# A change to a kernel

A Trainium2 kernel in raw Bass. Each change is traced through the code before it is run; then its result is given, and at the end why.

## The inputs

From the reference program:

~~~python
kernel_name = 'mk_flamingo_gated_d2_seqx_r4_8abd23'
~~~

The reference program's inputs, by name, type and shape:

~~~text
x: float32 [4, 1024, 256]
ctx_1024: float32 [4, 77, 256]
mask_BxS2_bk0: bool [4, 77]
g_xattn: float32 [2]
g_ffn: float32 [2]
L0_xattn_Wq: float32 [256, 256]
L0_xattn_bq: float32 [256]
L0_xattn_Wk: float32 [256, 256]
L0_xattn_bk: float32 [256]
L0_xattn_Wv: float32 [256, 256]
L0_xattn_bv: float32 [256]
L0_xattn_Wo: float32 [256, 256]
L0_xattn_bo: float32 [256]
L0_ffn_router_weight: float32 [8, 256]
L0_ffn_gate_up_proj: float32 [8, 256, 256]
L0_ffn_down_proj: float32 [8, 256, 128]
L0_ffn_shared_gate_w: float32 [512, 256]
L0_ffn_shared_up_w: float32 [512, 256]
L0_ffn_shared_down_w: float32 [256, 512]
L0_ffn_shared_expert_gate_w: float32 [1, 256]
L1_xattn_W_Q: float32 [256, 1024]
L1_xattn_W_K: float32 [256, 1024]
L1_xattn_W_V: float32 [256, 1024]
L1_xattn_W_O: float32 [1024, 256]
L1_ffn_gate_w: float32 [32, 256]
L1_ffn_w_gate_up: float32 [32, 256, 256]
L1_ffn_w_down: float32 [32, 128, 256]
L1_ffn_shared_w_gate_up: float32 [256, 256]
L1_ffn_shared_w_down: float32 [128, 256]
~~~

## The kernel

This version passes the check below. Parts that the changes do not touch are left out, as marked.

~~~python
from contextlib import ExitStack
import numpy as np
import concourse.bass as bass
from concourse import mybir
ALU = mybir.AluOpType
ACT = mybir.ActivationFunctionType
AX = mybir.AxisListType
F32 = mybir.dt.float32
BF16 = mybir.dt.bfloat16
I32 = mybir.dt.int32
P = 128
B, L, D = 4, 1024, 256
S = 77
T = B * L
TILES = T // P
CHUNK = 512
CT = CHUNK // P
CHUNKS = T // CHUNK
KD = D // P
BS = B * S
TOPK = 13
WROW = L + S - 1
E0, UNITS = 8, 12
R0 = E0 + 1
H1, DK = 16, 64
HS = H1 * S
EPS = 1e-5
E1, K1, CAP = 32, 4, 256
SLOTS = E1 * CAP
ROW = 260
NEG = -3.0e38
SENTINEL = 3.3e38
MASKED = -1.0e30
FAR = 1.0e6
def want(eng, sem, value):
    if isinstance(value, int) and value <= 0:
        return
    eng.wait_ge(sem, value)
def wait_apart(eng, sem, value, passed):
    if isinstance(value, int):
        want(eng, sem, value)
    else:
        eng.wait_ge(sem, value)
        eng.sem_inc(passed, 1)
# ... lines 45 to 47 left out
        self.eng, self.sem, self.base, self.i, self.local = eng, sem, 0, None, 0
# ... lines 49 to 64 left out
def build(nc, io):
    root = ExitStack()
    with root:
        def sem(name):
            return root.enter_context(nc.semaphore(name))
        def sb(name, shape, dt=F32, at=root):
            return at.enter_context(nc.sbuf_tensor(name, shape, dt))
        bank = root.enter_context(nc.psum_tensor("bank", [P, 8, 512], F32))
        x = sb("x_res", [P, TILES, D])
        ident = sb("ident", [P, P])
# ... lines 75 to 87 left out
        passed, passed_pool, passed_pe = sem("passed"), sem("passed_pool"), sem("passed_pe")
# ... lines 89 to 94 left out
        st_d = nc.dram_tensor("st_d", (B, S, 2 * L), F32, kind="Internal").ap()
        w_d = nc.dram_tensor("w_d", (B, WROW), F32, kind="Internal").ap()
        wqk_d = nc.dram_tensor("wqk_d", (B, D, HS), F32, kind="Internal").ap()
        vwo_d = nc.dram_tensor("vwo_d", (B, HS, D), F32, kind="Internal").ap()
        slots_d = nc.dram_tensor("slots_d", (SLOTS, ROW), F32, kind="Internal").ap()
        y_d = nc.dram_tensor("y_d", (T * K1, D), F32, kind="Internal").ap()
# ... lines 101 to 213 left out
                def _(pool):
                    pool.memset(ident[:], 0.0).then_inc(ident_zero, 1)
                    pool.memset(neghalf[:], -0.5).then_inc(consts_ready, 1)
                    pool.memset(signs[:, 0:3], 1.0).then_inc(consts_ready, 1)
                    pool.memset(signs[:, 3:4], -1.0).then_inc(consts_ready, 1)
                    pool.wait_ge(ident_zero, 1)
                    pool.affine_select(out=ident[:], in_=ident[:], compare_op=ALU.not_equal, fill=1.0, base=0,
                                       pattern=[[-1, P]], channel_multiplier=1).then_inc(ident_ready, 1)
                    pool.wait_ge(consts_ready, 3)
                    for c in range(CHUNKS):
                        ln_rstd_job(pool, c, c % 2)
# ... lines 225 to 457 left out
        with two:
# ... lines 459 to 476 left out
            CR = 2
# ... lines 478 to 480 left out
            QB = CHUNKS
# ... lines 482 to 492 left out
            with nc.Block() as block:
                @block.sync
                def _(sp):
                    sp.wait_ge(z_done, 1)
                    over = slots_d.rearrange("(p r) w -> p r w", p=P)
                    R = SLOTS // P
                    sp.dma_start(over, bass.AP(zrow[:].tensor, 0, [[ROW, P], [0, R], [1, ROW]])).then_inc(cleared, 16)
                    over = y_d.rearrange("(p r) w -> p r w", p=P)
                    R = T * K1 // P
                    for half in range(2):
                        sp.dma_start(over[:, half * R // 2:(half + 1) * R // 2, :],
                                     bass.AP(zrow[:].tensor, 0, [[ROW, P], [0, R // 2], [1, D]])).then_inc(cleared, 16)
                    sp.dma_start(mask_u[:], io["mask"].rearrange("b s -> (b s)").rearrange("(a n) -> a n", a=1))\
                      .then_inc(mask_in, 16)
                    sp.wait_ge(mt_ones, 1)
                    for c in range(2):
                        sp.dma_start(mt[0:S, c, :], bass.AP(w_d.tensor, c * CHUNK, [[1, S], [1, CHUNK]])).then_inc(mt_in[c], 16)
                    with sp.Fori(0, CHUNKS // 2 - 1) as i:
                        for par in range(2):
                            sp.wait_ge(ap_mm, 2 * i + (par + 1))
                            rows = bass.AP(w_d.tensor, par * CHUNK, [[WROW, B], [1, S], [1, CHUNK]])
                            sp.dma_start(mt[0:S, par, :], rows[bass.ds(i + 1, 1), :, :]).then_inc(mt_in[par], 16)
                    for par in range(2):
                        sp.wait_ge(mt_in[par], 16 * (CHUNKS // 2))
                    sp.wait_ge(cleared, 48)
                @block.gpsimd
                def _(pool):
                    pool.memset(zrow[:], 0.0).then_inc(z_zero, 1)
                    pool.memset(onerow[:], 1.0).then_inc(mask_done, 1)
                    pool.wait_ge(z_zero, 1)
                    pool.memset(zrow[:, D:D + 1].bitcast(I32), int(FAR)).then_inc(z_done, 1)
                    pool.wait_ge(mask_in, 16)
                    for b in range(B):
                        pool.tensor_scalar(mrow[:, b, :].rearrange("p (h s) -> p h s", h=H1),
                                           mask_u[:, b * S:(b + 1) * S].rearrange("p (a s) -> p a s", a=1)
                                           .broadcast_to([1, H1, S]), MASKED, None, ALU.mult).then_inc(mask_done, 1)
                    with pool.Fori(0, CHUNKS // 2) as i:
                        for par in range(2):
                            ln_rstd_job(pool, 2 * i + (QB + par), par)
# ... lines 532 to 567 left out
                    def route(c, par):
                        dve.wait_ge(lg_mm, c + 1)
                        dve.tensor_copy(lg[:, par, :, :], bank[:, 0, 0:CT * R0].rearrange("p (t e) -> p t e", e=R0))\
                           .then_inc(lg_out, 1)
                        wait_apart(dve, lg_out, c + 1, passed)
                        for t in range(CT):
                            last = dve.max(v8[:, par, t, :], lg[:, par, t, 0:E0])
                        step(last)
                        dve.tensor_tensor(z[:, par, 0, :], v8[:, par, :, 0], v8[:, par, :, 1], ALU.subtract)
                        dve.tensor_copy(z[:, par, 1, :], lg[:, par, :, E0]).then_inc(z_ready, 1)
                        step(dve.memset(v8[:, par, :, 2:8], SENTINEL))
                        for t in range(CT):
                            last = dve.match_replace(taken[:, par, t, :], v8[:, par, t, :], lg[:, par, t, 0:E0], NEG)
                        step(last)
# ... lines 582 to 684 left out
        three = ExitStack()
        with three:
            JC = -(-HS // P)
            JL = HS - (JC - 1) * P
            SPLIT = [(0, 6), (6, 5), (11, 5)]
# ... lines 690 to 693 left out
            wr1 = sb("wr1", [P, KD, E1], at=three)
            tri = sb("tri", [P, P], BF16, at=three)
            allone = sb("allone", [P, P], BF16, at=three)
# ... lines 697 to 706 left out
            xa = sb("xa", [P, 2, D], at=three)
            xaT = sb("xaT", [P, 2, KD, P], at=three)
            rows = sb("rows", [P, 2, K1, ROW], at=three)
            xbT = sb("xbT", [P, 2, KD, P], at=three)
            att = sb("att", [P, 2, HS], at=three)
            attT = sb("attT", [P, 2, JC, P], at=three)
            mx = sb("mx", [P, 2, H1], at=three)
            den = sb("den", [P, 2, 2, H1], at=three)
            lg1 = sb("lg1", [P, 2, E1], at=three)
            t8 = sb("t8", [P, 2, 8], at=three)
# ... lines 717 to 720 left out
            mselb = sb("mselb", [P, 2, E1], BF16, at=three)
            cum = sb("cum", [P, 2, E1], BF16, at=three)
# ... lines 723 to 734 left out
            w3_in, wqk_in, vwo_in = sem("w3_in"), sem("wqk_in"), sem("vwo_in")
            c3, c3_zero = sem("consts3"), sem("consts3_zero")
            a_xn, a_T, a_xT = sem("a_xn"), sem("a_T"), sem("a_xT")
            e_mm, sub_done, exp_done, den_ready, att_ready = (sem("e_mm"), sem("sub_done"), sem("exp_done"),
                                                              sem("den_ready"), sem("att_ready"))
            at_T, at_out, av_mm, av_added = sem("at_T"), sem("at_out"), sem("av_mm"), sem("av_added")
            b_xn, b_T, b_xT = sem("b_xn"), sem("b_T"), sem("b_xT")
            r_mm, r_out, ngm_ready, ew_ready, msel_ready = (sem("r_mm"), sem("r_out"), sem("ngm_ready"),
                                                            sem("ew_ready"), sem("msel_ready"))
            gu_mm, thg_ready, actS_ready, sd_mm, sd_added = (sem("gu_mm"), sem("thg_ready"), sem("actS_ready"),
                                                             sem("sd_mm"), sem("sd_added"))
            pos_mm, pos_read, place_ready = sem("pos_mm"), sem("pos_read"), sem("place_ready")
            sent = [sem("sent0"), sem("sent1")]
            d3 = sem("dve_steps_3")
            def steps_pipelined(eng, first, step_fn, chain=None, per=0):
                first()
                def run(n, par):
                    step_fn(n, par, n < TILES, 1 <= n <= TILES, 2 <= n < TILES + 2, 3 <= n)
                for n in range(4):
                    run(n, n % 2)
                rounds = (TILES - 6) // 2
                with eng.Fori(0, rounds) as i:
                    if chain:
                        chain.enter(i, per)
                    for par in range(2):
                        step_fn(2 * i + (4 + par), par, True, True, True, True)
                if chain:
                    chain.leave(rounds)
                for n in range(TILES - 2, TILES + 3):
                    run(n, n % 2)
            def tile(n):
                return x[:, bass.ds(n, 1), :].rearrange("p a n -> p (a n)")
            def ln_stats_tile(dve, s, n, par):
                r = ln[s]
                dve.bn_stats(r["bst"][:, par, :], tile(n)).then_inc(r["summed"], 1)
                wait_apart(dve, r["summed"], n + 1, passed)
                dve.bn_aggr(r["mv"][:, par, :], r["bst"][:, par, :]).then_inc(r["stats"], 1)
# ... lines 772 to 778 left out
            with nc.Block() as block:
                @block.sync
                def _(sp):
                    sp.dma_start(sgu[:], io["sgu1"].rearrange("(k p) n -> p k n", p=P)).then_inc(w3_in, 16)
                    sp.dma_start(sdn[:], io["sd1"]).then_inc(w3_in, 16)
                    sp.dma_start(wr1[:], io["wr1"].rearrange("(k p) n -> p k n", p=P)).then_inc(w3_in, 16)
                    for b in range(B):
                        if b >= 2:
                            sp.wait_ge(e_mm, 8 * (b - 1))
                        sp.dma_start(wqk[:, b % 2, :, :], wqk_d[b].rearrange("(k p) n -> p k n", p=P)).then_inc(wqk_in, 16)
                        sp.wait_ge(wqk_in, 16 * (b + 1))
                        if b >= 2:
                            sp.wait_ge(av_mm, 8 * (b - 1))
                        sp.dma_start(vwo[:, b % 2, 0:JC - 1, :],
                                     vwo_d[b, 0:(JC - 1) * P, :].rearrange("(j p) n -> p j n", p=P)).then_inc(vwo_in, 16)
                        sp.dma_start(vwo[0:JL, b % 2, JC - 1, :], vwo_d[b, (JC - 1) * P:HS, :]).then_inc(vwo_in, 16)
                        sp.wait_ge(vwo_in, 32 * (b + 1))
                    sp.wait_ge(w3_in, 48)
                @block.gpsimd
                def _(pool):
                    def first():
                        pool.memset(tri[:], 1.0).then_inc(c3_zero, 1)
                        pool.memset(allone[:], 1.0).then_inc(c3, 1)
                        pool.memset(onesf[:], 1.0).then_inc(c3, 1)
                        pool.memset(cum[:, 0, :], 0.0).then_inc(c3, 1)
                        pool.memset(rows[:], 0.0).then_inc(c3, 1)
                        for k in range(K1):
                            pool.memset(kth[:, k, :], 1.0 + k).then_inc(c3, 1)
                        pool.iota(outrow[:], pattern=[[K1 * P, TILES], [1, K1]], base=0, channel_multiplier=K1).then_inc(c3, 1)
                        pool.iota(ebase[:], pattern=[[CAP, E1]], base=0, channel_multiplier=0,
                                  allow_small_or_imprecise_dtypes=True).then_inc(c3, 1)
                        pool.wait_ge(c3_zero, 1)
                        pool.affine_select(out=tri[:], in_=tri[:], compare_op=ALU.is_gt, fill=0.0, base=0,
                                           pattern=[[1, P]], channel_multiplier=-1).then_inc(c3, 1)
                        for n in range(2):
                            ln_rstd_tile(pool, "a", n, n)
                    def step(n, par, scores, values, route, dispatch):
                        if route:
                            ln_rstd_tile(pool, "b", n - 2, par)
                        if dispatch:
                            wait_apart(pool, place_ready, n - 2, passed_pool)
                            for k in range(K1):
                                pool.indirect_dma_start(
                                    slots_d, bass.IndirectOffsetOnAxis(ap=place[:, 1 - par, k:k + 1], axis=0),
                                    rows[:, 1 - par, k, :], None, bounds_check=SLOTS - 1, oob_is_err=False)\
                                    .then_inc(sent[1 - par], 16)
                        if scores:
                            pool.wait_ge(den_ready, n + 1)
                            pool.tensor_tensor(att[:, par, :].rearrange("p (h s) -> p h s", h=H1),
                                               att[:, par, :].rearrange("p (h s) -> p h s", h=H1),
                                               den[:, par, 1, :].rearrange("p (h a) -> p h a", a=1)
                                               .broadcast_to([P, H1, S]), ALU.mult).then_inc(att_ready, 1)
                            if not isinstance(n, int) or n + 2 < TILES:
                                ln_rstd_tile(pool, "a", n + 2, par)
                    steps_pipelined(pool, first, step)
                    for par in range(2):
                        pool.wait_ge(sent[par], 16 * K1 * TILES // 2)
                @block.scalar
                def _(act):
                    def evict_a(n, par):
                        act.wait_ge(a_T, n + 1)
                        want(act, e_mm, n - 1)
                        act.activation(xaT[:, par, :, :].rearrange("p k t -> p (k t)"), bank[:, 6, 0:D], ACT.Copy)\
                           .then_inc(a_xT, 1)
                    def step(n, par, scores, values, route, dispatch):
                        if values:
                            for g in range(2):
                                act.wait_ge(at_T, 3 * n + (g - 2))
                                want(act, av_mm, n - 2)
                                act.activation(attT[:, 1 - par, 4 * g:4 * g + 4, :].rearrange("p j t -> p (j t)"),
                                               bank[:, 3 + g, :], ACT.Copy).then_inc(at_out, 1)
                        if scores:
                            act.wait_ge(sub_done, n + 1)
                            act.activation(att[:, par, :], att[:, par, :], ACT.Exp).then_inc(exp_done, 1)
                        if route:
                            act.wait_ge(b_T, n - 1)
                            want(act, gu_mm, n - 3)
                            act.activation(xbT[:, par, :, :].rearrange("p k t -> p (k t)"), bank[:, 6, 0:D], ACT.Copy)\
                               .then_inc(b_xT, 1)
                        if values:
                            act.wait_ge(at_T, 3 * n)
                            act.activation(attT[:, 1 - par, 8, :], bank[:, 3, 0:P], ACT.Copy)
                            act.activation(attT[0:JL, 1 - par, 9, :], bank[0:JL, 3, P:2 * P], ACT.Copy).then_inc(at_out, 1)
                        if route:
                            act.wait_ge(gu_mm, n - 1)
                            want(act, actS_ready, n - 3)
                            act.activation(thg[:, par, :], bank[:, 7, 0:P], ACT.Tanh, scale=0.5).then_inc(thg_ready, 1)
                            act.wait_ge(ngm_ready, n - 1)
                            act.activation(ew[:, par, :], lg1[:, par, :], ACT.Exp, bias=ngm[:, par, :]).then_inc(ew_ready, 1)
                        if scores and (not isinstance(n, int) or n + 1 < TILES):
                            evict_a(n + 1, 1 - par)
                    steps_pipelined(act, lambda: evict_a(0, 0), step)
                @block.vector
                def _(dve):
                    chain = Chain(dve, d3, passed)
                    def norm_a(n, par):
                        dve.wait_ge(ln["a"]["ready"], n + 1)
                        want(dve, a_T, n - 1)
                        dve.tensor_scalar(xa[:, par, :], tile(n), ln["a"]["mv"][:, par, 0:1], ln["a"]["rstd"][:, par, :],
                                          ALU.subtract, ALU.mult).then_inc(a_xn, 1)
                    def stats_a(n, par):
                        if n is not None:
                            wait_apart(dve, a_xn, n - 1, passed)
                            ln_stats_tile(dve, "a", n, par)
                    def softmax(n, par):
                        dve.wait_ge(e_mm, n + 1)
                        want(dve, at_T, 3 * n - 3)
                        for a, (h, count) in enumerate(SPLIT):
                            e = bank[:, a, 0:count * S].rearrange("p (h s) -> p h s", s=S)
                            last = dve.tensor_reduce(mx[:, par, h:h + count], e, AX.X, ALU.max)
                        chain(last)
                        for a, (h, count) in enumerate(SPLIT):
                            e = bank[:, a, 0:count * S].rearrange("p (h s) -> p h s", s=S)
                            m = mx[:, par, h:h + count].rearrange("p (h a) -> p h a", a=1).broadcast_to([P, count, S])
                            last = dve.tensor_tensor(att[:, par, h * S:(h + count) * S].rearrange("p (h s) -> p h s", s=S),
                                                     e, m, ALU.subtract)
                        last.then_inc(sub_done, 1)
                    def denominators(n, par):
                        dve.wait_ge(exp_done, n + 1)
                        chain(dve.tensor_reduce(den[:, par, 0, :], att[:, par, :].rearrange("p (h s) -> p h s", s=S),
                                                AX.X, ALU.add))
                        dve.reciprocal(den[:, par, 1, :], den[:, par, 0, :]).then_inc(den_ready, 1)
                    def over_k(ap):
                        return ap.rearrange("p (a e) -> p a e", a=1).broadcast_to([P, K1, E1])
                    def places(n, par):
                        dve.wait_ge(pos_mm, n + 1)
                        pos = bank[:, 6, 288:288 + E1]
                        dve.tensor_scalar(far[:, par, :], pos, float(CAP), FAR, ALU.is_ge, ALU.mult)
                        chain(dve.tensor_tensor(slot[:, par, :], pos, ebase[:], ALU.add))
                        dve.tensor_tensor(slot[:, par, :], slot[:, par, :], far[:, par, :], ALU.add).then_inc(pos_read, 1)
                        dve.wait_ge(pos_read, n + 1)
                        chain(dve.tensor_tensor(prod[:, par, :, :], hot[:, par, :, :], over_k(slot[:, par, :]), ALU.mult))
                        chain(dve.tensor_reduce(slotk[:, par, :], prod[:, par, :, :], AX.X, ALU.add))
                        want(dve, sent[par], 64 * (n // 2))
                        dve.tensor_copy(place[:, par, :], slotk[:, par, :]).then_inc(place_ready, 1)
                        dve.wait_ge(sd_mm, n + 1)
                        dve.scalar_tensor_tensor(tile(n), bank[:, 5, D:2 * D], tg[:, 3:4], tile(n), ALU.mult, ALU.add)\
                           .then_inc(sd_added, 1)
                    def norm_b(n, par):
                        dve.wait_ge(ln["b"]["ready"], n + 1)
# ... lines 919 to 923 left out
                        dve.tensor_scalar(rows[:, par, :, 0:D], src, ln["b"]["mv"][:, par, 0:1], ln["b"]["rstd"][:, par, :],
                                          ALU.subtract, ALU.mult).then_inc(b_xn, 1)
                    def add_values(n, par):
                        dve.wait_ge(av_mm, n + 1)
                        dve.tensor_tensor(tile(n), tile(n), bank[:, 5, 0:D], ALU.add).then_inc(av_added, 1)
                        wait_apart(dve, av_added, n + 1, passed)
                        wait_apart(dve, b_xn, n - 1, passed)
                        ln_stats_tile(dve, "b", n, par)
                    def route(n, par):
                        dve.wait_ge(r_mm, n + 1)
                        dve.tensor_copy(lg1[:, par, :], bank[:, 6, 256:256 + E1]).then_inc(r_out, 1)
                        wait_apart(dve, r_out, n + 1, passed)
                        chain(dve.max(t8[:, par, :], lg1[:, par, :]))
                        dve.tensor_scalar(ngm[:, par, :], t8[:, par, 0:1], -1.0, None, ALU.mult).then_inc(ngm_ready, 1)
                        chain(dve.memset(t8[:, par, K1:8], SENTINEL))
                        chain(dve.match_replace(tk[:, par, :], t8[:, par, :], lg1[:, par, :], NEG))
                        dve.tensor_scalar(mselb[:, par, :], tk[:, par, :], NEG, None, ALU.is_equal)
                        chain(dve.tensor_scalar(msel[:, par, :], tk[:, par, :], NEG, None, ALU.is_equal))
                        dve.tensor_tensor(cum[:, 1 - par, :], cum[:, par, :], mselb[:, par, :], ALU.add).then_inc(msel_ready, 1)
                        chain(dve.tensor_tensor_scan(key[:, par, :], onesf[:], msel[:, par, :], 0.0, ALU.mult, ALU.add))
                        chain(dve.tensor_tensor(key[:, par, :], key[:, par, :], msel[:, par, :], ALU.mult))
                        chain(dve.tensor_tensor(hot[:, par, :, :], over_k(key[:, par, :]), kth[:], ALU.is_equal))
                        dve.wait_ge(ew_ready, n + 1)
                        chain(dve.scalar_tensor_tensor(wn[:, par, :], msel[:, par, :], 1.0, ew[:, par, :],
                                                       ALU.mult, ALU.mult, accum_out=ws1[:, par, 0:1]))
                        chain(dve.reciprocal(ws1[:, par, 1:2], ws1[:, par, 0:1]))
                        chain(dve.tensor_scalar(wn[:, par, :], wn[:, par, :], ws1[:, par, 1:2], tg[:, 3:4], ALU.mult, ALU.mult))
                        chain(dve.tensor_tensor(prod[:, par, :, :], hot[:, par, :, :], over_k(wn[:, par, :]), ALU.mult))
                        chain(dve.tensor_reduce(wk[:, bass.ds(n, 1), :].rearrange("p a k -> p (a k)"),
                                                prod[:, par, :, :], AX.X, ALU.add))
                        dve.wait_ge(thg_ready, n + 1)
                        want(dve, sd_mm, n - 1)
                        chain(dve.scalar_tensor_tensor(hid[:, par, :], thg[:, par, :], 1.0, bank[:, 7, 0:P], ALU.add, ALU.mult))
                        dve.scalar_tensor_tensor(actS[:, par, :], hid[:, par, :], 0.5, bank[:, 7, P:2 * P], ALU.mult, ALU.mult)\
                           .then_inc(actS_ready, 1)
                    def first():
                        ln_stats_tile(dve, "a", 0, 0)
                        ln_stats_tile(dve, "a", 1, 1)
                        norm_a(0, 0)
                        dve.wait_ge(c3, 11)
                    def step(n, par, scores, values, routes, dispatch):
                        loop = not isinstance(n, int)
                        if scores:
                            if loop or n + 1 < TILES:
                                norm_a(n + 1, 1 - par)
                            softmax(n, par)
                        if dispatch:
                            places(n - 3, 1 - par)
                        if routes:
                            norm_b(n - 2, par)
                        if scores:
                            denominators(n, par)
                            if loop or n + 2 < TILES:
                                stats_a(n + 2, par)
                        if values:
                            add_values(n - 1, 1 - par)
                        if routes:
                            route(n - 2, par)
                    steps_pipelined(dve, first, step, chain, 36)
                @block.tensor
                def _(pe):
                    def transpose_a(n, par):
                        pe.wait_ge(a_xn, n + 1)
                        want(pe, r_out, n - 2)
                        want(pe, a_xT, n)
                        for k in range(KD):
                            last = pe.transpose(bank[:, 6, k * P:(k + 1) * P], xa[:, par, k * P:(k + 1) * P], ident[:])
                        last.then_inc(a_T, 1)
                    def first():
                        pe.wait_ge(w3_in, 48)
                        pe.wait_ge(c3, 11)
                        transpose_a(0, 0)
                    def score(n, par):
                        pe.wait_ge(wqk_in, 16 * (n // 8) + 16)
                        pe.wait_ge(a_xT, n + 1)
                        want(pe, sub_done, n)
                        for a, (h, count) in enumerate(SPLIT):
                            cols = slice(h * S, (h + count) * S)
                            to = bank[:, a, 0:count * S]
                            pe.matmul(to, onerow[0:1, :],
                                      mrow[0:1, bass.ds(n // 8, 1), cols].rearrange("p a n -> p (a n)"), start=True, stop=False)
                            for k in range(KD):
                                last = pe.matmul(to, xaT[:, par, k, :],
                                                 wqk[:, bass.ds((n // 8) % 2, 1), k, cols].rearrange("p a n -> p (a n)"),
                                                 start=False, stop=k == KD - 1)
                        last.then_inc(e_mm, 1)
                    def transpose_att(n, par, g):
                        if g == 0:
                            pe.wait_ge(att_ready, n + 1)
                        want(pe, at_out, 3 * n + (g - 1 if g != 1 else -1))
                        for j in range(4 * g, min(4 * g + 4, JC)):
                            w = min(P, HS - j * P)
                            last = pe.transpose(bank[0:w, 3 + g % 2, (j % 4) * P:(j % 4 + 1) * P],
                                                att[:, par, j * P:j * P + w], ident[:])
                        last.then_inc(at_T, 1)
                    def values_mm(n, par):
                        pe.wait_ge(vwo_in, 32 * (n // 8) + 32)
                        pe.wait_ge(at_out, 3 * n + 3)
                        want(pe, sd_added, n - 1)
                        want(pe, av_added, n)
                        for j in range(JC):
                            w = min(P, HS - j * P)
                            last = pe.matmul(bank[:, 5, 0:D], attT[0:w, par, j, :],
                                             vwo[0:w, bass.ds((n // 8) % 2, 1), j, :].rearrange("p a n -> p (a n)"),
                                             start=j == 0, stop=j == JC - 1)
                        last.then_inc(av_mm, 1)
                    def step(n, par, scores, values, routes, dispatch):
                        loop = not isinstance(n, int)
                        if scores:
                            score(n, par)
                        if dispatch:
                            m, mp = n - 3, 1 - par
                            pe.wait_ge(msel_ready, m + 1)
                            if loop or n < TILES:
                                pe.wait_ge(a_xT, n + 1)
                            wait_apart(pe, r_out, m + 1, passed_pe)
                            pe.matmul(bank[:, 6, 288:288 + E1], tri[:], mselb[:, mp, :], start=True, stop=False)
                            pe.matmul(bank[:, 6, 288:288 + E1], allone[:], cum[:, mp, :], start=False, stop=True)\
                              .then_inc(pos_mm, 1)
                            pe.wait_ge(actS_ready, m + 1)
                            pe.wait_ge(av_added, m + 2 if loop else min(m + 2, TILES))
                            pe.matmul(bank[:, 5, D:2 * D], actS[:, mp, :], sdn[:], start=True, stop=True).then_inc(sd_mm, 1)
                        if values:
                            transpose_att(n - 1, 1 - par, 0)
                            transpose_att(n - 1, 1 - par, 1)
                        if routes:
                            m = n - 2
                            pe.wait_ge(b_xn, m + 1)
                            want(pe, pos_read, m)
                            for k in range(KD):
                                last = pe.transpose(bank[:, 6, k * P:(k + 1) * P], rows[:, par, 0, k * P:(k + 1) * P], ident[:])
                            last.then_inc(b_T, 1)
                        if values:
                            transpose_att(n - 1, 1 - par, 2)
                            values_mm(n - 1, 1 - par)
                        if routes:
                            m = n - 2
                            pe.wait_ge(b_xT, m + 1)
                            for k in range(KD):
                                last = pe.matmul(bank[:, 6, 256:256 + E1], xbT[:, par, k, :], wr1[:, k, :],
                                                 start=k == 0, stop=k == KD - 1)
                            last.then_inc(r_mm, 1)
                            want(pe, actS_ready, m)
                            for half in range(2):
                                for k in range(KD):
                                    last = pe.matmul(bank[:, 7, half * P:(half + 1) * P], sgu[:, k, half * P:(half + 1) * P],
                                                     xbT[:, par, k, :], start=k == 0, stop=k == KD - 1)
                            last.then_inc(gu_mm, 1)
                        if scores and (loop or n + 1 < TILES):
                            transpose_a(n + 1, 1 - par)
                    steps_pipelined(pe, first, step)
        four = ExitStack()
        with four:
            NB = 4
            BLK = CAP // P
# ... lines 1079 to 1103 left out
                def _(sp):
                    def load(e, j):
                        sp.dma_start(xg[:, j, :, :], slots_d.rearrange("(e b p) w -> e p b w", p=P, b=BLK)
                                     [bass.ds(e, 1), :, :, :].rearrange("a p b w -> p (a b) w")).then_inc(in4[j], 16)
                        sp.dma_start(wgu[:, j, :, :], io["wgu1"].rearrange("e (k p) n -> e p k n", p=P)
                                     [bass.ds(e, 1), :, :, :].rearrange("a p k n -> p (a k) n")).then_inc(in4[j], 16)
                        sp.dma_start(wd[:, j, :], io["wd1"][bass.ds(e, 1), :, :].rearrange("a p n -> p (a n)"))\
                          .then_inc(in4[j], 16)
                    for e in range(NB):
                        load(e, e)
                    with sp.Fori(1, E1 // NB) as i:
                        for j in range(NB):
                            e = NB * i + j
                            sp.wait_ge(targets, e - (NB - 1))
                            sp.wait_ge(g_down, e - (NB - 1))
                            load(e, j)
                @block.gpsimd
                def _(pool):
                    def send(e, j):
                        wait_apart(pool, g_y, e + 1, passed_pool)
                        for b in range(BLK):
                            pool.indirect_dma_start(
                                y_d, bass.IndirectOffsetOnAxis(ap=target[:, j, b:b + 1], axis=0),
                                y[:, j, b, :], None, bounds_check=T * K1 - 1, oob_is_err=False).then_inc(sent4[j], 16)
                    with pool.Fori(0, E1 // NB) as i:
                        for j in range(NB):
                            send(NB * i + j, j)
                    for j in range(NB):
                        pool.wait_ge(sent4[j], 16 * BLK * (E1 // NB))
                @block.scalar
                def _(act):
                    def step(s, j, transposed, hidden, output):
                        if hidden:
                            act.wait_ge(g_mm, s)
                            want(act, g_hid, s - 2)
                            act.activation(sgE[:, (j + 1) % 2, :], bank[:, 2 + (j + 1) % 2, 0:CAP], ACT.Silu)\
                               .then_inc(g_silu, 1)
                        if transposed:
                            act.wait_ge(g_T, s + 1)
                            want(act, g_mm, s - 1)
                            act.activation(xgT[:, j % 2, :, :].rearrange("p k t -> p (k t)"), bank[:, j % 2, :],
                                           ACT.Copy).then_inc(g_xT, 1)
                    experts_pipelined(act, step)
                @block.vector
                def _(dve):
                    def step(s, j, transposed, hidden, output):
                        if transposed:
                            loop = not isinstance(s, int)
                            dve.wait_ge(in4[j], 48 * (s // NB) + 48 if loop else 48)
                            want(dve, sent4[j], 16 * BLK * (s // NB))
                            dve.tensor_copy(target[:, j, :], xg[:, j, :, D:D + 1].bitcast(I32)
                                            .rearrange("p b a -> p (b a)")).then_inc(targets, 1)
                        if hidden:
                            dve.wait_ge(g_silu, s)
                            want(dve, g_down, s - 2)
                            dve.tensor_tensor(hidT[:, (j + 1) % 2, :], sgE[:, (j + 1) % 2, :],
                                              bank[:, 2 + (j + 1) % 2, CAP:2 * CAP], ALU.mult).then_inc(g_hid, 1)
                        if output:
                            m = (j + 2) % NB
                            dve.wait_ge(g_down, s - 1)
                            want(dve, sent4[m], 16 * BLK * ((s - 2) // NB))
                            dve.tensor_copy(y[:, m, :, :].rearrange("p b n -> p (b n)"), bank[:, 4 + j % 2, :])\
                               .then_inc(g_y, 1)
                    experts_pipelined(dve, step)
# ... lines 1168 to 1205 left out
                def _(sp):
                    for c in range(CHUNKS):
                        want(sp, summed, CT * (c - 2))
                        sp.dma_start(yk[:, c % 3, :, :, :], y_d.rearrange("(n p k) d -> p n k d", p=P, k=K1)
                                     [:, c * CT:(c + 1) * CT, :, :]).then_inc(yk_in[c % 3], 16)
                    sp.wait_ge(done_out, 16 * CHUNKS)
                @block.scalar
                def _(act):
                    for c in range(CHUNKS):
                        act.wait_ge(summed, CT * (c + 1))
                        act.dma_start(out_v[:, c * CT:(c + 1) * CT, :], x[:, c * CT:(c + 1) * CT, :]).then_inc(done_out, 16)
                @block.vector
                def _(dve):
                    step = Chain(dve, d5, passed)
                    for c in range(CHUNKS):
                        dve.wait_ge(yk_in[c % 3], 16 * (c // 3 + 1))
                        for k in range(K1):
                            for t in range(CT):
                                row = x[:, c * CT + t, :]
                                last = dve.scalar_tensor_tensor(row, yk[:, c % 3, t, k, :], wk[:, c * CT + t, k:k + 1], row,
                                                                ALU.mult, ALU.add)
                                if k == K1 - 1:
                                    last.then_inc(summed, 1)
                            if k < K1 - 1:
                                step(last)
# ... lines 1231 to 1237 left out
def kernel(**inputs):
# ... lines 1239 to 1267 left out
    io = {k: nc.dram_tensor(f"in_{k}", v.shape, mybir.dt.from_np(v.dtype), kind="ExternalInput").ap()
          for k, v in arrays.items()}
    io["out"] = nc.dram_tensor("result", (T, D), F32, kind="ExternalOutput").ap()
# ... lines 1271 to 1274 left out
~~~

## The check

Each version is built for the chip and then run in the instruction-level simulator with its race detector on. The run must end, and the outputs must be finite and agree with the reference within bounds. A version can fail by a data race, a semaphore race, a deadlock, NaN or inf, wrong values, a read of memory that it has not written, or a refusal by the build. The simulator fills memory that was never written with NaN and refuses most reads of bytes that still belong to an earlier tile.

## Change 1, to the kernel above

~~~diff
--- before.py
+++ after.py
@@ -710,7 +710,7 @@
             xbT = sb("xbT", [P, 2, KD, P], at=three)
             att = sb("att", [P, 2, HS], at=three)
             attT = sb("attT", [P, 2, JC, P], at=three)
-            mx = sb("mx", [P, 2, H1], at=three)
+            mx = sb("mx", [P, 2, 2, H1], at=three)
             den = sb("den", [P, 2, 2, H1], at=three)
             lg1 = sb("lg1", [P, 2, E1], at=three)
             t8 = sb("t8", [P, 2, 8], at=three)
@@ -735,7 +735,7 @@
             w3_in, wqk_in, vwo_in = sem("w3_in"), sem("wqk_in"), sem("vwo_in")
             c3, c3_zero = sem("consts3"), sem("consts3_zero")
             a_xn, a_T, a_xT = sem("a_xn"), sem("a_T"), sem("a_xT")
-            e_mm, sub_done, exp_done, den_ready, att_ready = (sem("e_mm"), sem("sub_done"), sem("exp_done"),
+            e_mm, mx_ready, exp_done, den_ready, att_ready = (sem("e_mm"), sem("mx_ready"), sem("exp_done"),
                                                               sem("den_ready"), sem("att_ready"))
             at_T, at_out, av_mm, av_added = sem("at_T"), sem("at_out"), sem("av_mm"), sem("av_added")
             b_xn, b_T, b_xT = sem("b_xn"), sem("b_T"), sem("b_xT")
@@ -838,35 +838,46 @@
                     def evict_a(n, par):
                         act.wait_ge(a_T, n + 1)
                         want(act, e_mm, n - 1)
-                        act.activation(xaT[:, par, :, :].rearrange("p k t -> p (k t)"), bank[:, 6, 0:D], ACT.Copy)\
+                        act.activation(xaT[:, par, :, :].rearrange("p k t -> p (k t)"), bank[:, 6, D:2 * D], ACT.Copy)\
                            .then_inc(a_xT, 1)
+                    def exps(n, par, a):
+                        h0, count = SPLIT[a]
+                        if a == 0:
+                            act.wait_ge(mx_ready, n + 1)
+                            want(act, att_ready, n - 1)
+                        for i in range(count):
+                            h = h0 + i
+                            last = act.activation(att[:, par, h * S:(h + 1) * S], bank[:, a, i * S:(i + 1) * S], ACT.Exp,
+                                                  bias=mx[:, par, 1, h:h + 1], accum_out=den[:, par, 0, h:h + 1])
+                        last.then_inc(exp_done, 1)
                     def step(n, par, scores, values, route, dispatch):
+                        if route:
+                            act.wait_ge(b_T, n - 1)
+                            want(act, gu_mm, n - 3)
+                            act.activation(xbT[:, par, :, :].rearrange("p k t -> p (k t)"), bank[:, 6, 0:D], ACT.Copy)\
+                               .then_inc(b_xT, 1)
                         if values:
                             for g in range(2):
                                 act.wait_ge(at_T, 3 * n + (g - 2))
                                 want(act, av_mm, n - 2)
                                 act.activation(attT[:, 1 - par, 4 * g:4 * g + 4, :].rearrange("p j t -> p (j t)"),
                                                bank[:, 3 + g, :], ACT.Copy).then_inc(at_out, 1)
-                        if scores:
-                            act.wait_ge(sub_done, n + 1)
-                            act.activation(att[:, par, :], att[:, par, :], ACT.Exp).then_inc(exp_done, 1)
-                        if route:
-                            act.wait_ge(b_T, n - 1)
-                            want(act, gu_mm, n - 3)
-                            act.activation(xbT[:, par, :, :].rearrange("p k t -> p (k t)"), bank[:, 6, 0:D], ACT.Copy)\
-                               .then_inc(b_xT, 1)
-                        if values:
                             act.wait_ge(at_T, 3 * n)
                             act.activation(attT[:, 1 - par, 8, :], bank[:, 3, 0:P], ACT.Copy)
                             act.activation(attT[0:JL, 1 - par, 9, :], bank[0:JL, 3, P:2 * P], ACT.Copy).then_inc(at_out, 1)
+                        if scores:
+                            if not isinstance(n, int) or n + 1 < TILES:
+                                evict_a(n + 1, 1 - par)
+                            exps(n, par, 0)
                         if route:
                             act.wait_ge(gu_mm, n - 1)
                             want(act, actS_ready, n - 3)
                             act.activation(thg[:, par, :], bank[:, 7, 0:P], ACT.Tanh, scale=0.5).then_inc(thg_ready, 1)
                             act.wait_ge(ngm_ready, n - 1)
                             act.activation(ew[:, par, :], lg1[:, par, :], ACT.Exp, bias=ngm[:, par, :]).then_inc(ew_ready, 1)
-                        if scores and (not isinstance(n, int) or n + 1 < TILES):
-                            evict_a(n + 1, 1 - par)
+                        if scores:
+                            exps(n, par, 1)
+                            exps(n, par, 2)
                     steps_pipelined(act, lambda: evict_a(0, 0), step)
                 @block.vector
                 def _(dve):
@@ -880,29 +891,22 @@
                         if n is not None:
                             wait_apart(dve, a_xn, n - 1, passed)
                             ln_stats_tile(dve, "a", n, par)
-                    def softmax(n, par):
+                    def largest(n, par):
                         dve.wait_ge(e_mm, n + 1)
-                        want(dve, at_T, 3 * n - 3)
+                        want(dve, exp_done, 3 * n - 3)
                         for a, (h, count) in enumerate(SPLIT):
                             e = bank[:, a, 0:count * S].rearrange("p (h s) -> p h s", s=S)
-                            last = dve.tensor_reduce(mx[:, par, h:h + count], e, AX.X, ALU.max)
+                            last = dve.tensor_reduce(mx[:, par, 0, h:h + count], e, AX.X, ALU.max)
                         chain(last)
-                        for a, (h, count) in enumerate(SPLIT):
-                            e = bank[:, a, 0:count * S].rearrange("p (h s) -> p h s", s=S)
-                            m = mx[:, par, h:h + count].rearrange("p (h a) -> p h a", a=1).broadcast_to([P, count, S])
-                            last = dve.tensor_tensor(att[:, par, h * S:(h + count) * S].rearrange("p (h s) -> p h s", s=S),
-                                                     e, m, ALU.subtract)
-                        last.then_inc(sub_done, 1)
+                        dve.tensor_scalar(mx[:, par, 1, :], mx[:, par, 0, :], -1.0, None, ALU.mult).then_inc(mx_ready, 1)
                     def denominators(n, par):
-                        dve.wait_ge(exp_done, n + 1)
-                        chain(dve.tensor_reduce(den[:, par, 0, :], att[:, par, :].rearrange("p (h s) -> p h s", s=S),
-                                                AX.X, ALU.add))
+                        dve.wait_ge(exp_done, 3 * n + 3)
                         dve.reciprocal(den[:, par, 1, :], den[:, par, 0, :]).then_inc(den_ready, 1)
                     def over_k(ap):
                         return ap.rearrange("p (a e) -> p a e", a=1).broadcast_to([P, K1, E1])
                     def places(n, par):
                         dve.wait_ge(pos_mm, n + 1)
-                        pos = bank[:, 6, 288:288 + E1]
+                        pos = bank[:, 7, 288:288 + E1]
                         dve.tensor_scalar(far[:, par, :], pos, float(CAP), FAR, ALU.is_ge, ALU.mult)
                         chain(dve.tensor_tensor(slot[:, par, :], pos, ebase[:], ALU.add))
                         dve.tensor_tensor(slot[:, par, :], slot[:, par, :], far[:, par, :], ALU.add).then_inc(pos_read, 1)
@@ -931,7 +935,7 @@
                         ln_stats_tile(dve, "b", n, par)
                     def route(n, par):
                         dve.wait_ge(r_mm, n + 1)
-                        dve.tensor_copy(lg1[:, par, :], bank[:, 6, 256:256 + E1]).then_inc(r_out, 1)
+                        dve.tensor_copy(lg1[:, par, :], bank[:, 7, 256:256 + E1]).then_inc(r_out, 1)
                         wait_apart(dve, r_out, n + 1, passed)
                         chain(dve.max(t8[:, par, :], lg1[:, par, :]))
                         dve.tensor_scalar(ngm[:, par, :], t8[:, par, 0:1], -1.0, None, ALU.mult).then_inc(ngm_ready, 1)
@@ -963,31 +967,32 @@
                         dve.wait_ge(c3, 11)
                     def step(n, par, scores, values, routes, dispatch):
                         loop = not isinstance(n, int)
-                        if scores:
-                            if loop or n + 1 < TILES:
-                                norm_a(n + 1, 1 - par)
-                            softmax(n, par)
                         if dispatch:
                             places(n - 3, 1 - par)
                         if routes:
                             norm_b(n - 2, par)
                         if scores:
-                            denominators(n, par)
+                            if loop or n + 1 < TILES:
+                                norm_a(n + 1, 1 - par)
+                            largest(n, par)
+                        if routes:
+                            route(n - 2, par)
+                        if scores:
                             if loop or n + 2 < TILES:
                                 stats_a(n + 2, par)
+                            denominators(n, par)
                         if values:
                             add_values(n - 1, 1 - par)
-                        if routes:
-                            route(n - 2, par)
-                    steps_pipelined(dve, first, step, chain, 36)
+                    steps_pipelined(dve, first, step, chain, 34)
                 @block.tensor
                 def _(pe):
                     def transpose_a(n, par):
                         pe.wait_ge(a_xn, n + 1)
-                        want(pe, r_out, n - 2)
+                        want(pe, b_xT, n - 2)
                         want(pe, a_xT, n)
                         for k in range(KD):
-                            last = pe.transpose(bank[:, 6, k * P:(k + 1) * P], xa[:, par, k * P:(k + 1) * P], ident[:])
+                            last = pe.transpose(bank[:, 6, (KD + k) * P:(KD + k + 1) * P], xa[:, par, k * P:(k + 1) * P],
+                                                ident[:])
                         last.then_inc(a_T, 1)
                     def first():
                         pe.wait_ge(w3_in, 48)
@@ -996,8 +1001,8 @@
                     def score(n, par):
                         pe.wait_ge(wqk_in, 16 * (n // 8) + 16)
                         pe.wait_ge(a_xT, n + 1)
-                        want(pe, sub_done, n)
                         for a, (h, count) in enumerate(SPLIT):
+                            want(pe, exp_done, 0 if isinstance(n, int) and n == 0 else 3 * n + (a - 2))
                             cols = slice(h * S, (h + count) * S)
                             to = bank[:, a, 0:count * S]
                             pe.matmul(to, onerow[0:1, :],
@@ -1029,48 +1034,45 @@
                         last.then_inc(av_mm, 1)
                     def step(n, par, scores, values, routes, dispatch):
                         loop = not isinstance(n, int)
-                        if scores:
-                            score(n, par)
                         if dispatch:
                             m, mp = n - 3, 1 - par
                             pe.wait_ge(msel_ready, m + 1)
-                            if loop or n < TILES:
-                                pe.wait_ge(a_xT, n + 1)
-                            wait_apart(pe, r_out, m + 1, passed_pe)
-                            pe.matmul(bank[:, 6, 288:288 + E1], tri[:], mselb[:, mp, :], start=True, stop=False)
-                            pe.matmul(bank[:, 6, 288:288 + E1], allone[:], cum[:, mp, :], start=False, stop=True)\
+                            pe.wait_ge(actS_ready, m + 1)
+                            pe.matmul(bank[:, 7, 288:288 + E1], tri[:], mselb[:, mp, :], start=True, stop=False)
+                            pe.matmul(bank[:, 7, 288:288 + E1], allone[:], cum[:, mp, :], start=False, stop=True)\
                               .then_inc(pos_mm, 1)
-                            pe.wait_ge(actS_ready, m + 1)
                             pe.wait_ge(av_added, m + 2 if loop else min(m + 2, TILES))
                             pe.matmul(bank[:, 5, D:2 * D], actS[:, mp, :], sdn[:], start=True, stop=True).then_inc(sd_mm, 1)
+                        if scores:
+                            score(n, par)
+                        if routes:
+                            m = n - 2
+                            pe.wait_ge(b_xn, m + 1)
+                            pe.wait_ge(a_xT, n + 1 if loop else min(n + 1, TILES))
+                            for k in range(KD):
+                                last = pe.transpose(bank[:, 6, k * P:(k + 1) * P], rows[:, par, 0, k * P:(k + 1) * P], ident[:])
+                            last.then_inc(b_T, 1)
                         if values:
                             transpose_att(n - 1, 1 - par, 0)
                             transpose_att(n - 1, 1 - par, 1)
                         if routes:
-                            m = n - 2
-                            pe.wait_ge(b_xn, m + 1)
+                            pe.wait_ge(b_xT, m + 1)
                             want(pe, pos_read, m)
                             for k in range(KD):
-                                last = pe.transpose(bank[:, 6, k * P:(k + 1) * P], rows[:, par, 0, k * P:(k + 1) * P], ident[:])
-                            last.then_inc(b_T, 1)
-                        if values:
-                            transpose_att(n - 1, 1 - par, 2)
-                            values_mm(n - 1, 1 - par)
-                        if routes:
-                            m = n - 2
-                            pe.wait_ge(b_xT, m + 1)
-                            for k in range(KD):
-                                last = pe.matmul(bank[:, 6, 256:256 + E1], xbT[:, par, k, :], wr1[:, k, :],
+                                last = pe.matmul(bank[:, 7, 256:256 + E1], xbT[:, par, k, :], wr1[:, k, :],
                                                  start=k == 0, stop=k == KD - 1)
                             last.then_inc(r_mm, 1)
-                            want(pe, actS_ready, m)
                             for half in range(2):
                                 for k in range(KD):
                                     last = pe.matmul(bank[:, 7, half * P:(half + 1) * P], sgu[:, k, half * P:(half + 1) * P],
                                                      xbT[:, par, k, :], start=k == 0, stop=k == KD - 1)
                             last.then_inc(gu_mm, 1)
+                        if values:
+                            transpose_att(n - 1, 1 - par, 2)
                         if scores and (loop or n + 1 < TILES):
                             transpose_a(n + 1, 1 - par)
+                        if values:
+                            values_mm(n - 1, 1 - par)
                     steps_pipelined(pe, first, step)
         four = ExitStack()
         with four:
~~~

### Trace

1. The diff in order.
- `mx` becomes `[P, 2, 2, H1]`: plane 0 holds the maxima, plane 1 their negatives.
- `sub_done` is replaced by `mx_ready`.
- ScalarE: `evict_a` reads bank 6 columns 256:512. New `exps` reads banks 0-2 and writes `att` and `den[:, par, 0, :]`, with `exp_done` now 3 per tile. The step is reordered.
- VectorE: `largest` replaces `softmax`, `denominators` keeps only the reciprocal, `pos` and the router logits are read from bank 7, the step is reordered, and the chain count goes from 36 to 34.
- TensorE: `transpose_a` writes bank 6 columns 256:512 and waits on `b_xT`. `score` waits on `exp_done` per bank. The position and router matmuls move to bank 7. The step is reordered, and the waits on `r_out` and the second wait on `actS_ready` go.

2. Are the operands and size legal? `mx` grows by 2*16*4 = 128 bytes per partition, which is small. `exps` has one `[P,1]` bias, reads PSUM, and writes fp32 SBUF with an SBUF accumulator. Six heads at 77 columns make 462, inside a 512-column bank. Bank 7 now holds gate/up in 0:256, router logits in 256:288 and positions in 288:320, disjoint and within 512. Nothing is illegal here.

3. Does the `exp_done` arithmetic hold? After tile k it is 3k+3. `score(n)` bank a waits 3n+a-2: n=1 gives 1, 2, 3, exactly the `exps(0, a)` values; n=5 gives 13, 14, 15, and tile 4's values are 13, 14, 15. Tile 0 waits for nothing. `largest(n)` waits 3n-3, which is `exps(n-2, 2)`, so `mx[:, par, 1, :]` is free. `denominators(n)` waits 3n+3, after all three banks. Matching.

4. Can `exps` overwrite `att` or `den` too early? `want(act, att_ready, n - 1)` means Pool finished tile n-2, and Pool waited on `den_ready` for it. TensorE's reads of that `att` slot raise `at_T` to 3(n-1); ScalarE has already waited `at_T >= 3n` in the same step. Both are covered. `mx_ready` follows `chain(last)`, so ScalarE and VectorE do not meet in banks 0-2.

5. Is the chain count right? `places` has 3 calls, `largest` 1, `route` 13 (max, memset, match_replace, msel, scan, key, hot, wn, reciprocal, wn, prod, reduce, hid). That is 17 per tile, 34 per trip. `Chain.leave` is partly left out, but the constant agrees.

6. Does the new order deadlock? Take step n=4.
- TensorE does positions(1), score(4), b-transposes(2), att transposes g0/g1 of 3, router(2), gate/up(2), g2, transpose_a(5), values(3).
- ScalarE needs `b_T >= 3`, then `at_T` 10, 11, 12, then `a_T >= 6` from transpose_a(5), then `mx_ready >= 5`. TensorE's g2 waits `at_out >= 10`, already given by g0's eviction. Transpose_a(5) waits `b_xT >= 3` and `a_xT >= 5`, both earlier.
- VectorE does places(1), norm_b(2), norm_a(5), largest(4), route(2), stats_a(6), denominators(4), add_values(3). `route(2)` needs `ew_ready >= 3`, which ScalarE gives after `exps(4, 0)`, and that needs `largest(4)`. `denominators(4)` needs `exp_done >= 15`, after `ew`, so after `route`'s `ngm_ready`.
- Pool's rstd for 6 follows `den_ready` 5, and stats_a(6) comes before it. `values_mm(3)` needs `sd_added >= 2` from places(1).

At n=0, norm_a(1) uses the prologue's rstd. At the tail, `min(n + 1, TILES)` caps `a_xT` and `min(m + 2, TILES)` caps `av_added`. No cycle among printed waits; `ln_rstd_tile` and part of `norm_b` are left out.

7. Is bank 6 kept to one engine at a time? B-transposes(n-2) wait `a_xT >= n+1`, so `evict_a(n)` has read. `transpose_a(n+1)` wants `b_xT >= n-1`, which is the eviction of tile n-2. Its other want, `a_xT >= n+1`, covers the previous a-read. Bank 6 is closed by `want(pe, b_xT, n - 2)` and the `a_xT` wait, and for the last tiles by `pe.wait_ge(b_xT, m + 1)`.

8. Is `cum` safe? Positions for tile n-3 read `cum[:, mp, :]`, the half that `route(n-2)` writes. `places(n-3)` waits `pos_mm` earlier in VectorE's step, which closes it.

9. Is bank 7 kept to one engine at a time? Positions(m) wait `actS_ready >= m+1`, behind every earlier bank 7 read. VectorE reads `pos`, increments `pos_read`, and the router matmul has `want(pe, pos_read, m)`. That side holds. Then TensorE runs:
`last = pe.matmul(bank[:, 7, 256:256 + E1], xbT..., wr1...)`; `last.then_inc(r_mm, 1)`;
and, with no wait in between, `pe.matmul(bank[:, 7, half * P:(half + 1) * P], sgu...)`, four matmuls writing all 128 partitions of bank 7.
VectorE meanwhile has `dve.wait_ge(r_mm, n + 1)` then `dve.tensor_copy(lg1[:, par, :], bank[:, 7, 256:256 + E1])`. At tile 0 (n=2), `r_mm` = 1 frees the copy while the gate/up matmuls of tile 0 are being issued.

10. Does anything order that pair? The copy waits only for `r_mm`; `gu_mm` is incremented after the four matmuls and VectorE meets it only indirectly, first through `ew_ready`, much later. TensorE next looks at `r_out` nowhere. Its `pos_read` wait concerns tile m-1. So a VectorE read and TensorE writes of one bank in the same quadrants are unordered. Disjoint columns do not help: the Trainium skill's PSUM page says a different address in the same bank and quadrant still collides, and asks for semaphores by bank and quadrant. Before the change the logits lay in bank 6 while gate/up wrote bank 7.

11. Is there a second meeting? ScalarE's tanh reads `bank[:, 7, 0:P]` after `gu_mm >= n-1`, and nothing makes the `lg1` copy finish before that. Read against read on one bank counts as a collision too. It is less pressing than step 9, since the matmuls come first.

12. Weighing: arithmetic, WAR hazards on SBUF, bank 6 and progress all hold on the printed lines. The fault is bank 7: the `lg1` copy against the gate/up matmuls behind `r_mm`, present for every tile and first met at tile 0. Values would be intact by address, so the failure expected is a PSUM bank conflict reported by the race detector.

Verdict before the run: it fails with a data race (chance of passing: 10 in 100).

### Result

The version failed with a data race.

~~~text
PsumBankConflict: PSUM bank conflict (core 0): DVE READ(bank) and the earlier PE WRITE(bank) both use PSUM bank 7, partitions 0-31, and nothing orders them: the earlier instruction is PE instruction #1313 and engine DVE is only synchronized with PE instructions through #1309.
Prior Instruction I-4959 :  PE Matmult out=[dt.float32@bank_set+3712:[[4096, 128], [1, 128]]] in=[dt.float32@xbT_set+128:[[512, 128], [1, 128]], dt.float32@shared_gate_up_set+384:[[512, 128], [1, 128]]] start_tensor_calc=False stop_tensor_calc=True tile_size=(128, 128) tile_position=(0, 0)  update:S[gu_mm]++1
Current Instruction I-4085 : DVE TensorCopy wait:S[r_mm]>=1 out=[dt.float32@lg1_set:[[64, 128], [1, 32]]] in=[dt.float32@bank_set+3840:[[4096, 128], [1, 32]]]  update:S[r_out]++1
~~~

## Trying a fix

Steps 9 and 10 found this fault. PE Matmult I-4959, which increments `gu_mm`, is the earlier write. DVE TensorCopy I-4085 waits only for `S[r_mm]>=1`, so its order reaches #1309, not #1313. A repair must put the copy before the gate/up writes; that also closes step 11.

~~~diff
--- before.py
+++ after.py
@@ -1063,4 +1063,5 @@
                                                  start=k == 0, stop=k == KD - 1)
                             last.then_inc(r_mm, 1)
+                            pe.wait_ge(r_out, m + 1)
                             for half in range(2):
                                 for k in range(KD):
~~~

The gate/up matmuls now start after the `lg1` copy, and the tanh follows them through `gu_mm`, so both bank 7 meetings close. The new wait needs `places(n - 3)`, `norm_b(n - 2)`, `norm_a(n + 1)` and `largest(n)`, whose inputs TensorE has already issued or other engines owe from earlier work; no cycle shows. Only VectorE raises `r_out`, each time after a later `r_mm`. The remaining risk is a fault in the reordered loop or left-out lines that the early stop hid. Chance of passing: 82 in 100.

The patched version passed the check.

The run confirms that the patch is free of reported races and deadlocks; the patched version was not run on a chip. It cures the fault and gives up the overlap of the `lg1` copy with the gate/up matmuls. "A repair must put the copy before the gate/up writes" is too strong: VectorE's copy could wait for `gu_mm` instead, with a ScalarE wait for `r_out` before the tanh.

## Why change 1 failed

The deciding rule is that engines must be ordered by bank and quadrant, not by address; it comes from the Trainium skill's PSUM page. Before the change the logits lay in bank 6 while gate/up filled bank 7, so a copy freed before gate/up ended met no write in its own bank. By the PSUM page a chip would be harmed: the collision raises an error and a colliding read mostly returns wrong data (not run).

The trace in hindsight. The forecast was right. Step 9 decided it, and step 10 supplied the rule. One claim is false for a chip: step 12's "Values would be intact by address"; the PSUM page says colliding readers mostly get wrong data. The recounts hold: 17 chain calls per tile and 34 per trip, `exp_done` 13, 14, 15 for tile 4, `at_out` 10.

Step 11's second meeting, tanh against the `lg1` copy, was real on the printed lines, though the message does not name it; the patched version closes it too, because the tanh waits for `gu_mm`, whose matmuls now follow the copy. Steps 5 and 6 leaned on `Chain.leave`, `ln_rstd_tile` and part of `norm_b`, which are left out. The patched version ran to the end with one wait more than step 6 traced, which supports its finding of no deadlock.

To carry over. When a change moves a matmul result into a PSUM bank that another group also fills, check that the reader is ordered against every matmul into the same quadrants of that bank, either before the next group starts or after the last one ends, and that readers of those quadrants on two engines are ordered with each other, even when their columns are disjoint.
